# A change to a kernel

A Trainium2 kernel in raw Bass. Each change is traced through the code before it is run; then its result is given, and at the end why.

## The inputs

From the reference program:

~~~python
kernel_name = 'mk_vit_tower_d1_tok_img512_r4_bef040'
~~~

The reference program's inputs, by name, type and shape:

~~~text
x: float32 [128, 3, 224, 224]
L0_tok_W: float32 [128, 2352]
L0_tok_b: float32 [128]
L0_tok_class_token: float32 [1, 128]
L0_tok_pos_embed: float32 [65, 128]
L0_attn_W_ih: float32 [512, 128]
L0_attn_W_hh: float32 [512, 128]
L0_attn_b_ih: float32 [512]
L0_attn_b_hh: float32 [512]
L0_ffn_router_w: float32 [16, 128]
L0_ffn_router_b: float32 [16]
L0_ffn_w1: float32 [16, 512, 128]
L0_ffn_b1: float32 [16, 512]
L0_ffn_w2: float32 [16, 128, 512]
L0_ffn_b2: float32 [16, 128]
~~~

## The kernel

This version passes the check below. Parts that the changes do not touch are left out, as marked.

~~~python
from contextlib import ExitStack
import numpy as np
import concourse.bass as bass
from concourse import mybir
P = 128
B, C, IMG, GRID, HID = 128, 3, 224, 8, 128
PATCH = IMG // GRID
IN_D = C * PATCH * PATCH
T = GRID * GRID + 1
KC = IN_D // P
KREST = IN_D - KC * P
KBIAS = 64
KS = 8
E, FF = 16, 512
FC = FF // P
TOKENS = T * B
HALVES = 2
ROWS = HALVES * P
CAP = TOKENS + ROWS
TILES_B = (2 * TOKENS - E) // ROWS + E
ROW = HID + 2
EPS = 1e-5
W_SCALE = 1024.0
G_SCALE = 256.0
E_SCALE = 256.0
# ... lines 26 to 38 stand in the diff
    c = np.zeros((P, C_END), np.float32)
    c[:, C_ID:C_TRI] = np.eye(P)
    c[:, C_TRI:C_ONE] = np.triu(np.ones((P, P)), 1)
    c[:, C_ONE:C_IOTA] = 1.0
    c[:, C_IOTA:C_EBASE] = np.tile(np.arange(E) - E, UG)
# ... lines 44 to 49 left out
def tower(nc, x, w, w_rest, cls, pos, w_ih, w_hh, b_ih, b_hh, rw, rb, we, b1, b2, const, out):
    F32, F16, I32 = mybir.dt.float32, mybir.dt.float16, mybir.dt.int32
    ALU, ACT, AX = mybir.AluOpType, mybir.ActivationFunctionType, mybir.AxisListType
    ctx = ExitStack()
    with ctx:
        def sb(name, shape, dt=F32):
            return ctx.enter_context(nc.sbuf_tensor(name, shape, dt))
        def sem(name):
            return ctx.enter_context(nc.semaphore(name))
        sent = nc.dram_tensor("sent", [E * CAP + ROWS, ROW], F32, kind="Internal").ap()
        back = nc.dram_tensor("back", [2 * TOKENS, HID], F32, kind="Internal").ap()
        cst = sb("cst", [P, C_END])
        tri16 = sb("tri16", [P, P], F16)
        ones16 = sb("ones16", [P, P], F16)
# ... lines 64 to 77 left out
        late = ex_lo[:, E // 2:E, :, :].rearrange("p e m f -> p (e m f)").bitcast(F32)
# ... lines 79 to 82 left out
        h0 = sb("h0", [P, 4, HID])
        stats = sb("stats", [P, 2, 6])
        mv = sb("mv", [P, 2, 2])
        veps = sb("veps", [P, 2])
# ... lines 87 to 96 left out
        GATE_AT = (1, 0, 4, 2)
# ... lines 98 to 100 left out
        h2 = sb("h2", [HID, 2, B])
# ... lines 102 to 113 left out
        mask16 = sb("mask16", [P, UG, E], F16)
        rank = sb("rank", [P, UG, E])
        second = sb("second", [P, UG])
        gates = sb("gates", [P, 2, T])
        total = sb("total", [P, T])
        tag = sb("tag", [P, T, 2])
# ... lines 120 to 127 stand in the diff
        pad = sb("pad", [P, HALVES, ROW])
        arena = patches[:, :, :, :].rearrange("p q c b -> p (q c b)")
        used = [0]
        def part(words):
            used[0] += words
# ... lines 133 to 139 stand in the diff
        hlo = [part(FC * ROWS // 2).bitcast(F16) for _ in range(4)]
        b2r = part(4 * HID).rearrange("p (a h) -> p a h", a=4)
        bk = [patches[:, i, 0:2 * CT, :] for i in range(NX)]
        bank = [ctx.enter_context(nc.psum_tensor(f"bank{i}", [P, 512], F32)) for i in range(8)]
# ... lines 144 to 155 stand in the diff
        ones_in = sem("ones_in")
        setup_act = sem("setup_act")
        setup_dve = sem("setup_dve")
        x_in = [sem(f"x_in{i}") for i in range(NX)]
        pos_in = [sem(f"pos_in{i}") for i in range(NPOS)]
        hi_done, lo_done, tok_done = sem("hi_done"), sem("lo_done"), sem("tok_done")
        h0_done, xn_done = sem("h0_done"), sem("xn_done")
# ... lines 163 to 165 left out
        gates_ps, gates_done = sem("gates_ps"), sem("gates_done")
        cab_done, c_done = sem("cab_done"), sem("c_done")
        tc_done, h_hi_done, h_done, h_lo_done = sem("tc_done"), sem("h_hi_done"), sem("h_done"), sem("h_lo_done")
        h_ps, h1_done = sem("h_ps"), sem("h1_done")
        yn_done = sem("yn_done")
        yT_ps, yT_done = sem("yT_ps"), sem("yT_done")
        logit_ps = sem("logit_ps")
        r_logits, r_dve, r_rank = sem("r_logits"), sem("r_dve"), sem("r_rank")
        ids_done = sem("ids_done")
# ... lines 175 to 184 stand in the diff
        up_ps, gelu_done, hhi_done, hlo_done = sem("up_ps"), sem("gelu_done"), sem("hhi_done"), sem("hlo_done")
        down_ps, y_done = sem("down_ps"), sem("y_done")
        tagged, dst_done = sem("tagged"), sem("dst_done")
        y_out = [sem(f"y_out{i}") for i in range(NO)]
# ... lines 189 to 191 left out
        out_done = sem("out_done")
        N_FIRST, N_CONST = 6, 3
# ... lines 194 to 206 stand in the diff
        def quick(g):
            return SIZES[g] < UG
        def starting(g):
            return STARTS[g + 1] - 1 + 3
        def ready(g):
            return starting(g) + (2 if quick(g) else 4)
        def send_slots():
            slots, n, room = {}, 0, 0
            for t in range(T):
# ... lines 216 to 218 left out
                if room == 0:
                    n, room = n + 1, (2 if n % 2 else 1) if t >= STARTS[4] else 1
# ... lines 221 to 226 stand in the diff
            there = [k for k, t in ((0, n + 2), (1, n - 1)) if 0 <= t <= T - 1]
            return slice(there[0], there[-1] + 1) if there else None
        def normed(n):
            return (n + 3)
        def rows_of(region, row):
            return region[bass.ds(row, ROWS), :].rearrange("(p a) w -> p a w", a=HALVES)
        def rows_sent(eng, t):
            eng.wait_ge(sent_done[t % NP], (t // NP + 1) * 32)
        def patches_in(eng, t):
            eng.wait_ge(x_in[(t - 1) % NX], ((t - 1) // NX + 1) * 32)
        block = ctx.enter_context(nc.Block())
        @block.sync
        def _(sp):
# ... lines 240 to 253 left out
            def step(n):
                t = n + 6
                if 2 <= t <= T - 1:
                    if t <= NX:
                        sp.wait_ge(ones_in, t)
                    else:
                        sp.wait_ge(tok_done, (t - NX))
                        sp.wait_ge(lo_done, (t - NX))
                    load_patches(t)
                t = n + 4
                if 0 <= t <= T - 1:
                    if t >= NPOS:
                        through(sp, h0_done, t - NPOS)
                    sp.dma_start(posr[:, t % NPOS, :],
                                 pos[bass.ds(t, 1), :].rearrange("a h -> (a h)").partition_broadcast(P)
                                 ).then_inc(pos_in[t % NPOS], 16)
                if n == -3:
                    for dst, src in ((rws[:, :], rw), (rbs[:, :, :], rb.partition_broadcast(P)), (b1s[:, :], b1)):
                        sp.dma_start(dst, src).then_inc(const_in, 16)
                if 0 <= n <= PIECES - 1:
                    if n >= 4:
# ... lines 275 to 293 stand in the diff
                    row = sp.value_load(tabi[0:1, 1, bass.ds(j, 1)], min_val=0, max_val=E * CAP)
# ... lines 295 to 307 stand in the diff
            def load(m):
                q = m % NX
                if m >= NX:
                    through(sp, add_b, m - NX)
# ... lines 312 to 315 left out
            for m in range(steps):
                through(sp, add_b, m)
                sp.dma_start(out[:, m * CT:(m + 1) * CT, :], h1[:, m * CT:(m + 1) * CT, :]).then_inc(out_done, 16)
# ... lines 319 to 322 left out
        def _(act):
# ... lines 324 to 343 left out
            def step(n):
# ... lines 345 to 381 left out
                if 0 <= t <= T - 1:
# ... lines 383 to 385 left out
                    act.activation(xT_hi[:, t % 2, :], ps_T[:, 0:P], ACT.Copy).then_inc(xT_hi_done, 1)
                if 0 <= n <= PIECES - 1:
                    act.wait_ge(ex_in[n % 4], (n // 4 + 1) * 16)
                    flat_hi = ex_hi[:, :, :, :].rearrange("p e m f -> p (e m f)")
# ... lines 390 to 403 stand in the diff
                for i in range(2):
                    cols = slice(i * ROWS, (i + 1) * ROWS)
                    last = act.activation(up[:, cols], up[:, cols], ACT.Gelu,
                                          bias=b1s[:, bass.ds(e * FC + 2 * half + i, 1)], scale=1.0 / E_SCALE)
                last.then_inc(gelu_done, 1)
            def round_off(n, half):
                act.wait_ge(gelu_done, 2 * n + half + 1)
                if n >= 4:
                    through(act, down_ps, n - 4)
                act.activation(hhi[n % 4][:, half * 512:(half + 1) * 512], ps_up(n, half)[:, :],
# ... lines 414 to 419 stand in the diff
                    round_off(n - 1, 1)
# ... lines 421 to 427 stand in the diff
            for m in range(T // CT):
                q = m % NX
# ... lines 430 to 432 left out
                for i in range(CT):
                    t = m * CT + i
                    last = act.activation(bk[q][:, 2 * i + 1, :], bk[q][:, 2 * i + 1, :], ACT.Identity,
                                          scale=gates[:, 1, t:t + 1])
                last.then_inc(scaled_second, 1)
        @block.vector
        def _(dve):
# ... lines 440 to 445 left out
            dve.memset(pad[:, :, :], 0.0).then_inc(setup_dve, 1)
            dve.wait_ge(setup_dve, 1)
            dve.memset(pad[:, :, HID:HID + 1], NO_ROW)
            dve.wait_ge(setup_act, 2)
            dve.scalar_tensor_tensor(wlo[:, :, :].rearrange("p a b -> p (a b)"), ws_raw.rearrange("p a b -> p (a b)"),
# ... lines 451 to 456 stand in the diff
                dve.tensor_tensor(lbias[:, 2, :], lbias[:, 0, :], lbias[:, 1, :], ALU.add).then_inc(setup_dve, 1)
                dve.wait_ge(setup_dve, 3)
                dve.tensor_tensor(lbias[:, 2, :], lbias[:, 2, :], cst[:, C_BSC:C_POW], ALU.mult).then_inc(setup_dve, 1)
                dve.wait_ge(setup_act, 3)
                dve.scalar_tensor_tensor(wih_lo[:, :, :].rearrange("p a b -> p (a b)"),
                                         wih.rearrange("p a b -> p (a b)"), G_SCALE,
                                         wih_hi[:, :, :].rearrange("p a b -> p (a b)"), ALU.mult,
                                         ALU.subtract).then_inc(setup_dve, 1)
                dve.scalar_tensor_tensor(whh_lo[:, :, :].rearrange("p a b -> p (a b)"),
                                         whh.rearrange("p a b -> p (a b)"), 0.5 * G_SCALE,
                                         whh_hi[:, :, :].rearrange("p a b -> p (a b)"), ALU.mult,
                                         ALU.subtract).then_inc(setup_dve, 1)
            def step(n):
# ... lines 470 to 479 left out
                if pre:
                    src0 = h0[:, t0 % 4, :]
                    dve.wait_ge(pos_in[t0 % NPOS], (t0 // NPOS + 1) * 16)
                    if t0 == 0:
                        dve.wait_ge(first_in, 16 * N_FIRST)
                        dve.tensor_tensor(src0, h0[:, 3, :], posr[:, 0, :], ALU.mult).then_inc(h0_done, 1)
                    else:
                        dve.wait_ge(tok_done, t0)
                        dve.scalar_tensor_tensor(src0, ps_tok[t0 % 2][:, 0:HID], 1.0 / W_SCALE,
                                                 posr[:, t0 % NPOS, :], ALU.mult, ALU.mult).then_inc(h0_done, 1)
# ... lines 490 to 496 stand in the diff
                    dve.bn_stats(stats[:, 0, :], src0).then_inc(st1, 1)
                if post:
                    through(dve, h1_done, t1)
                    dve.bn_stats(stats[:, 1, :], src1).then_inc(st2, 1)
                if pre:
                    through(dve, st1, t0)
                    ins = dve.bn_aggr(mv[:, 0, :], stats[:, 0, :])
                if post:
                    through(dve, st2, t1)
                    ins = dve.bn_aggr(mv[:, 1, :], stats[:, 1, :])
# ... lines 507 to 538 left out
                if 1 <= t <= T - 1:
                    q, r = (t - 1) % NX, (t - 1) % 2
                    dve.wait_ge(hi_done, t)
                    dve.tensor_tensor(xlo[r][:, :, :], xraw[q][:, 0:KS, :], xhi[r][:, :, :],
                                      ALU.subtract).then_inc(lo_done, 1)
# ... lines 544 to 548 left out
                for g in range(GROUPS):
                    pieces = (route_first, route_first_mask, route_second, route_second_mask)
                    if quick(g) and 0 <= n - starting(g) <= 1:
                        for route in pieces[2 * (n - starting(g)):2 * (n - starting(g)) + 2]:
# ... lines 553 to 558 stand in the diff
                    self.L = lg[:, t0:t0 + m, :]
                    self.D, self.K, self.L2, self.iota = (
                        a[:, 0:m, :] for a in (below, cand, rest, cst[:, C_IOTA:C_EBASE].rearrange(
# ... lines 562 to 565 left out
                def by(self, ins):
                    ins.then_inc(r_dve, 1)
                    self.count += 1
                def seen(self):
                    dve.wait_ge(r_dve, self.g * R + self.count)
# ... lines 571 to 607 left out
            def route_second_mask(g, t0, m):
                r = Group(g, t0, m, 9)
                r.seen()
                r.mask(1)
                r.by(dve.tensor_tensor(mask16[:, 0:m, :], r.OH[0], r.OH[1], ALU.add))
                assert r.count == R_MASK
# ... lines 614 to 623 stand in the diff
                if g >= 1:
# ... lines 625 to 680 stand in the diff
                dve.tensor_tensor(hlo[n % 4][:, cols], ps_up(n, half)[:, :], hhi[n % 4][:, cols],
                                  ALU.subtract).then_inc(hlo_done, 1)
            def step_b(n):
                j = n + 1
                if 0 <= j <= TILES_B - 1:
# ... lines 686 to 711 stand in the diff
                    dve.scalar_tensor_tensor(dsti[n % NO], xt[n % 4][:, :, HID + 1], tabj[:, 0, n:n + 1],
                                             xt[n % 4][:, :, HID], ALU.not_equal, ALU.add).then_inc(dst_done, 1)
                if 0 <= j <= TILES_B - 1:
                    remainder(j, 1)
                if n == TILES_B // 2:
                    below_most()
            def below_most():
# ... lines 719 to 725 stand in the diff
            dve.reciprocal(gates[:, 0, :], total[:, :]).then_inc(gate_done, 1)
            dve.wait_ge(gate_done, 2)
            dve.tensor_tensor(gates[:, 1, :], top[:, 1, :], gates[:, 0, :], ALU.mult).then_inc(gate_done, 1)
            dve.wait_ge(gate_done, 3)
            for m in range(T // CT):
                q = m % NX
                dve.wait_ge(bk_in[q], 16 * (m // NX + 1))
                for i in range(CT):
                    t = m * CT + i
                    ins = dve.scalar_tensor_tensor(h1[:, t, :], bk[q][:, 2 * i, :], gates[:, 0, t:t + 1],
                                                   h1[:, t, :], ALU.mult, ALU.add)
                ins.then_inc(add_a, 1)
# ... lines 738 to 743 left out
        def _(pool):
            sends = send_slots()
            def step(n):
                piece = n - 1
                if 0 <= piece <= PIECES - 1:
                    through(pool, ex_hi_done, piece)
                    flat_hi = ex_hi[:, :, :, :].rearrange("p e m f -> p (e m f)")
                    flat_lo = ex_lo[:, :, :, :].rearrange("p e m f -> p (e m f)")
                    here = bass.ds(piece * PIECE, PIECE)
                    pool.tensor_tensor(flat_lo[:, here], ex_raw[:, piece % 4, :], flat_hi[:, here],
                                       ALU.subtract).then_inc(ex_lo_done, 1)
                both = norms(n)
                if both:
                    pool.wait_ge(veps_done, normed(n))
                    if n - 1 >= 1:
                        through(pool, yn_done, n - 2)
                    pool.tensor_tensor(rstd[:, both], veps[:, both],
                                       cst[:, C_POW:C_POW + 1].to_broadcast([P, both.stop - both.start]),
                                       ALU.pow).then_inc(rstd_done, 1)
                for g in range(GROUPS):
                    if ready(g) + 1 == n:
                        pool.wait_ge(r_dve, (g + 1) * R)
                        if g >= 4:
                            for k in range(STARTS[g - 4], STARTS[g - 3]):
                                rows_sent(pool, k)
                        m, a = SIZES[g], STARTS[g] % NP
                        pool.tensor_copy(slot_own[:, g % 4, :, 0:m], slotf[:, :, 0:m]).then_inc(ids_done, 1)
                        for k in range(STARTS[g], STARTS[g + 1]):
                            if k >= NP:
                                rows_sent(pool, k - NP)
                        pool.tensor_copy(pay[:, a:a + m, HID:ROW], tag[:, STARTS[g]:STARTS[g + 1], :]
                                         ).then_inc(tagged, 1)
                for t in sends.get(n, ()):
                    g, col = place(t)
                    pool.wait_ge(ids_done, (g + 1))
                    through(pool, tagged, g)
                    through(pool, yn_done, t)
                    for k in range(2):
                        pool.indirect_dma_start(
# ... lines 783 to 797 stand in the diff
            ident = cst[:, C_ID:C_TRI]
            def project(t, a, b):
                bank_of, q, r = ps_tok[t % 2][:, 0:HID], (t - 1) % NX, (t - 1) % 2
                for c in range(a, b):
# ... lines 802 to 806 left out
                    for k, (l, w_) in enumerate(parts):
                        last = pe.matmul(bank_of, l, w_, start=(c == KS and k == 0), stop=(c == KS - 1 and k == 2))
                return last
            def step(n):
                if 0 <= n <= T - 1:
# ... lines 812 to 820 left out
                    for g in range(4):
                        last = pe.matmul(here[:, g * B:(g + 1) * B], whh_hi[:, g, :], h2_lo[:, (n - 1) % 2, :],
                                         start=False, stop=True, skip_group_check=True)
                    last.then_inc(gates_ps, 1)
                t = n - 1
                if 0 <= t <= T - 1:
# ... lines 827 to 836 stand in the diff
                        through(pe, yT_done, t - 1)
                    pe.transpose(ps_T[:, P:2 * P], pay[:, t % NP, 0:HID], ident).then_inc(yT_ps, 1)
                t = n + 1
                if 0 <= t <= T - 1:
# ... lines 841 to 843 left out
                    for g in range(4):
                        for k, (w_, r) in enumerate(((wih_hi, xT_hi), (wih_hi, xT_lo), (wih_lo, xT_hi))):
                            pe.matmul(ps_gate[t % 2][:, g * B:(g + 1) * B], w_[:, g, :], r[:, t % 2, :],
                                      start=(g == 0 and k == 0), stop=False, skip_group_check=True)
                for g in range(GROUPS):
# ... lines 849 to 858 stand in the diff
                if 1 <= t <= T - 1:
# ... lines 860 to 864 left out
                    if t == 1:
                        pe.wait_ge(setup_act, 2)
                        pe.wait_ge(setup_dve, 2)
                    pe.wait_ge(lo_done, t)
                    project(t, 0, KS).then_inc(tok_done, 1)
                t = n + 2
                if 0 <= t <= T - 1:
                    if t == 0:
                        pe.wait_ge(first_in, 16 * N_FIRST)
                        pe.wait_ge(setup_act, 3)
                        pe.wait_ge(setup_dve, 6)
# ... lines 876 to 878 left out
                    pe.transpose(ps_T[:, 0:P], xn[:, t % 2, :], ident).then_inc(xT_ps, 1)
                t = n - 2
                if 0 <= t <= T - 1:
                    through(pe, yT_done, t)
                    g, col = place(t)
                    if t == 0:
# ... lines 885 to 911 stand in the diff
                    x_hi, x_lo = xTs[n % 2][:, 0:ROWS], xTs[n % 2][:, ROWS:2 * ROWS]
# ... lines 913 to 918 stand in the diff
                                w1 = w_[:, bass.ds(e, 1), 0, c * P:(c + 1) * P].rearrange("p a f -> p (a f)")
                                last = pe.matmul(ps_up(n, half)[:, i * ROWS:(i + 1) * ROWS], w1, r,
                                                 start=(k == 0), stop=(k == 2))
                        last.then_inc(up_ps, 1)
                j = n - 2
# ... lines 924 to 941 stand in the diff
    a = {k: np.asarray(v) for k, v in inputs.items()}
    def whole(v):
# ... lines 944 to 947 left out
    w2 = a["L0_ffn_w2"].reshape(E, HID, FC, P).transpose(3, 0, 2, 1)
# ... lines 949 to 973 left out
~~~

## The check

Each version is built for the chip and then run in the instruction-level simulator with its race detector on. The run must end, and the outputs must be finite and agree with the reference within bounds. A version can fail by a data race, a semaphore race, a deadlock, NaN or inf, wrong values, a read of memory that it has not written, or a refusal by the build. The simulator fills memory that was never written with NaN and refuses most reads of bytes that still belong to an earlier tile.

## Change 1, to the kernel above

~~~diff
--- before.py
+++ after.py
@@ -26,13 +26,18 @@
 PIECE = 256
 PIECES = E * 2 * FF // PIECE
 UG = 8
-SIZES = [8] * 5 + [4] * 5 + [3, 2]
+SIZES = [8] * 6 + [6, 4, 4, 3]
+EARLY_GROUPS = 6
+EARLY = 32
+SINGLE = 10
+AHEAD = 64
+assert EARLY <= -(-(2 * P * sum(SIZES[:EARLY_GROUPS]) - E * (ROWS - 1)) // ROWS)
 NX = 4
 NPOS = 4
 NP = 24
 NO_ROW = float(1 << 20)
 CT = 5
-NO = 8
+NO = 12
 C_ID, C_TRI, C_ONE, C_IOTA, C_EBASE, C_TOK, C_BSC, C_POW, C_J = np.cumsum([0, P, P, P, UG * E, E, T, 4, 1]).tolist()
 C_END = C_J + 1
 def constants():
@@ -120,8 +125,9 @@
         count = sb("count", [P, E])
         slotf = sb("slotf", [P, 2, UG])
         slot_own = sb("slot_own", [P, 4, 2, UG], I32)
-        tabs = sb("tabs", [P, 10, E])
+        tabs = sb("tabs", [P, 14, 2 * E])
         tab1 = sb("tab1", [P, 3])
+        tabj = sb("tabj", [P, 2, TILES_B])
         diagonals = sb("diagonals", [P, 2, TILES_B])
         tabi = sb("tabi", [1, 2, TILES_B], I32)
         padi = sb("padi", [1, E], I32)
@@ -133,7 +139,6 @@
             return arena[:, used[0] - words:used[0]]
         xt = [part(HALVES * ROW).rearrange("p (a w) -> p a w", a=HALVES) for _ in range(4)]
         dsti = [part(HALVES).bitcast(I32) for _ in range(NO)]
-        tabj = part(2 * TILES_B).rearrange("p (a j) -> p a j", a=2)
         yo = [part(HALVES * HID).rearrange("p (a h) -> p a h", a=HALVES) for _ in range(NO)]
         xTs = [part(ROWS).bitcast(F16) for _ in range(2)]
         hhi = [part(FC * ROWS // 2).bitcast(F16) for _ in range(4)]
@@ -144,12 +149,23 @@
         ps_tok = bank[0:2]
         ps_gate = bank[2:4]
         ps_T, ps_h, ps_logit, ps_rank = bank[4:8]
-        ps_down = bank[0:2]
+        def ps_hT(t):
+            return ps_h[:, 0:P] if t < T - 1 else ps_T[:, 0:P]
         def ps_logits(a, b):
             return ps_logit[:, a * E:b * E]
-        ps_in = [b[:, 0:ROWS] for b in bank[6:8]]
+        def alternates(j):
+            return j >= SINGLE and j % 2 == 1
+        def previous(j):
+            return max([i for i in range(j) if alternates(i) == alternates(j)], default=None)
+        def ps_in(j):
+            return bank[4 if alternates(j) else 0][:, 0:ROWS]
+        def ps_down(j):
+            return bank[6 if alternates(j) else 1][:, 0:HALVES * HID]
         def ps_up(n, half):
-            return bank[2 + 2 * (n % 2) + half]
+            return bank[(3, 7, 2, 5)[2 * (n % 2) + half]]
+        def ps_ranks(g, a, b):
+            return (ps_rank[:, a * E:b * E] if ready(g) <= AHEAD else ps_logit[:, (UG + a) * E:(UG + b) * E])
+        ps_plan = (ps_rank[:, (UG + 1) * E:], ps_logit[:, (UG + 1) * E:])
         first_in = sem("first_in")
         const_in = sem("const_in")
         w_in, ws_in = sem("w_in"), sem("ws_in")
@@ -175,10 +191,11 @@
         sent_done = [sem(f"sent_done{i}") for i in range(NP)]
         ex_in = [sem(f"ex_in{i}") for i in range(4)]
         ex_hi_done, ex_lo_done = sem("ex_hi_done"), sem("ex_lo_done")
-        plan, plan_diagonals = sem("plan"), sem("plan_diagonals")
-        plan_ps, plan_done = sem("plan_ps"), sem("plan_done")
-        pad_rows = sem("pad_rows")
-        pads_sp, pads_act = sem("pads_sp"), sem("pads_act")
+        tabs_clear = sem("tabs_clear")
+        plan_a, plan_b = sem("plan_a"), sem("plan_b")
+        plan_diagonals, plan_ps, plan_read = sem("plan_diagonals"), sem("plan_ps"), sem("plan_read")
+        early_done, late_done = sem("early_done"), sem("late_done")
+        pad_rows, pads = sem("pad_rows"), sem("pads")
         xt_in = [sem(f"xt_in{i}") for i in range(4)]
         b2_in = [sem(f"b2_in{i}") for i in range(4)]
         in_ps, in_hi, in_done = sem("in_ps"), sem("in_hi"), sem("in_done")
@@ -194,13 +211,19 @@
         R_MASK, R = 12, 16
         GROUPS = len(SIZES)
         STARTS = np.cumsum([0] + SIZES).tolist()
-        LAST_SLOT = T - 1 + 6
-        def slots_a(eng, step, last=LAST_SLOT):
-            for n in range(-5, last + 1):
-                step(n)
-        def slots_b(eng, step):
-            for n in range(-3, TILES_B + 3):
-                step(n)
+        def slots(step, tile, steps_first=False):
+            for n in range(-5, AHEAD + TILES_B + 4):
+                if n <= AHEAD or steps_first:
+                    step(n)
+                if n >= AHEAD - 3:
+                    tile(n - AHEAD)
+                if n > AHEAD and not steps_first:
+                    step(n)
+        def tiles_planned(eng, j):
+            if j == 0:
+                eng.wait_ge(early_done, 2)
+            if j == EARLY:
+                eng.wait_ge(late_done, 2)
         def place(t):
             g = max(i for i in range(GROUPS) if STARTS[i] <= t)
             return g, t - STARTS[g]
@@ -221,6 +244,8 @@
                 slots.setdefault(n, []).append(t)
                 room -= 1
             return slots
+        PLAN_A, PLAN_B = ready(EARLY_GROUPS - 1), ready(GROUPS - 1)
+        assert PLAN_A + 7 <= AHEAD - 3 and PLAN_B + 8 <= AHEAD + EARLY - 3
         def through(eng, s, t):
             eng.wait_ge(s, (t + 1))
         def norms(n):
@@ -275,19 +300,28 @@
                         through(sp, ex_lo_done, n - 4)
                     sp.dma_start(ex_raw[:, n % 4, :], we[:, bass.ds(n * PIECE, PIECE)]
                                  ).then_inc(ex_in[n % 4], 16)
-            slots_a(sp, step)
-            sp.wait_ge(pad_rows, 1)
-            for e in range(0, E, 2):
-                row = sp.value_load(padi[0:1, e:e + 1], min_val=0, max_val=E * CAP - ROWS)
-                sp.dma_start(rows_of(sent, row), pad[:, :, :]).then_inc(pads_sp, 16)
-            for t in range(T - NP, T):
-                rows_sent(sp, t)
-            sp.wait_ge(pads_sp, 16 * E // 2)
-            sp.wait_ge(pads_act, 16 * (E // 2 + 1))
-            sp.wait_ge(plan_done, 1)
+                if n == 10:
+                    sp.wait_ge(setup_dve, 2)
+                    sp.dma_start(rows_of(sent, E * CAP), pad[:, :, :]).then_inc(pads, 16)
+                e = n - PLAN_B - 4
+                if 0 <= e <= E - 1:
+                    if e == 0:
+                        sp.wait_ge(pad_rows, 1)
+                    row = sp.value_load(padi[0:1, e:e + 1], min_val=0, max_val=E * CAP - ROWS)
+                    sp.dma_start(rows_of(sent, row), pad[:, :, :]).then_inc(pads, 16)
             def step_b(n):
                 j = n + 3
                 if 0 <= j <= TILES_B - 1:
+                    if j == 0:
+                        sp.wait_ge(tok_done, (T - 1 - 3))
+                        sp.wait_ge(lo_done, (T - 1 - 3))
+                        for t in range(STARTS[EARLY_GROUPS] - NP, STARTS[EARLY_GROUPS]):
+                            rows_sent(sp, t)
+                    if j == EARLY:
+                        for t in range(T - NP, T):
+                            rows_sent(sp, t)
+                        sp.wait_ge(pads, 16 * (E + 1))
+                    tiles_planned(sp, j)
                     if j >= 4:
                         through(sp, in_ps, j - 4)
                         through(sp, dst_done, j - 4)
@@ -295,13 +329,16 @@
                     sp.dma_start(xt[j % 4], rows_of(sent, row)).then_inc(xt_in[j % 4], 16)
                 j = n + 1
                 if 0 <= j <= TILES_B - 1:
+                    if j == 0:
+                        sp.wait_ge(tok_done, (T - 1))
+                        sp.wait_ge(lo_done, (T - 1))
                     if j >= 4:
                         through(sp, y_done, j - 4)
                     e = sp.value_load(tabi[0:1, 0, bass.ds(j, 1)], min_val=0, max_val=E - 1)
                     sp.dma_start(b2r[:, j % 4, :],
                                  b2[bass.ds(e, 1), :].rearrange("a h -> (a h)").partition_broadcast(P)
                                  ).then_inc(b2_in[j % 4], 16)
-            slots_b(sp, step_b)
+            slots(step, step_b)
             for q in range(NO):
                 sp.wait_ge(y_out[q], 16 * HALVES * len(range(q, TILES_B, NO)))
             steps = T // CT
@@ -390,14 +427,8 @@
                     piece = ex_raw[:, n % 4, :]
                     act.activation(flat_hi[:, bass.ds(n * PIECE, PIECE)], piece, ACT.Copy, scale=E_SCALE)
                     act.activation(piece, piece, ACT.Copy, scale=E_SCALE).then_inc(ex_hi_done, 1)
-            slots_a(act, step)
-            act.activation(tc[:, 0:1], tc[:, 0:1], ACT.Gelu)
-            act.wait_ge(pad_rows, 1)
-            act.dma_start(rows_of(sent, E * CAP), pad[:, :, :]).then_inc(pads_act, 16)
-            for e in range(1, E, 2):
-                row = act.value_load(padi[0:1, e:e + 1], min_val=0, max_val=E * CAP - ROWS)
-                act.dma_start(rows_of(sent, row), pad[:, :, :]).then_inc(pads_act, 16)
-            act.wait_ge(plan_done, 1)
+                if n == T - 1:
+                    act.activation(veps[:, 0:1], cst[:, C_ONE:C_ONE + 1], ACT.Gelu)
             def gelu(n, half, e):
                 act.wait_ge(up_ps, 2 * n + half + 1)
                 up = ps_up(n, half)
@@ -414,6 +445,7 @@
                                ACT.Copy).then_inc(hhi_done, 1)
             def step_b(n):
                 if 0 <= n <= TILES_B - 1:
+                    tiles_planned(act, n)
                     e = act.value_load(tabi[0:1, 0, n:n + 1], min_val=0, max_val=E - 1)
                     gelu(n, 0, e)
                 if 0 <= n - 1 <= TILES_B - 1:
@@ -421,7 +453,7 @@
                 if 0 <= n <= TILES_B - 1:
                     gelu(n, 1, e)
                     round_off(n, 0)
-            slots_b(act, step_b)
+            slots(step, step_b)
             act.wait_ge(under, 2)
             act.activation(lg[:, :, :], lg[:, :, :], ACT.Exp)
             act.activation(top[:, 1, :], top[:, 1, :], ACT.Exp).then_inc(exp_done, 1)
@@ -451,6 +483,7 @@
                                      W_SCALE, whi[:, :, :].rearrange("p a b -> p (a b)"), ALU.mult,
                                      ALU.subtract).then_inc(setup_dve, 1)
             def constants_in():
+                dve.memset(tabs[:, :, :], 0.0).then_inc(tabs_clear, 1)
                 dve.wait_ge(first_in, 16 * N_FIRST)
                 dve.tensor_copy(count[:, :], cst[:, C_EBASE:C_TOK])
                 dve.tensor_copy(tag[:, :, 0], cst[:, C_TOK:C_BSC])
@@ -490,7 +523,7 @@
                 if post:
                     through(dve, h_ps, t1)
                     src1 = h1[:, t1, :]
-                    dve.scalar_tensor_tensor(src1, ps_h[:, 0:P], 0.5, h0[:, t1 % 4, :], ALU.mult,
+                    dve.scalar_tensor_tensor(src1, ps_hT(t1), 0.5, h0[:, t1 % 4, :], ALU.mult,
                                              ALU.add).then_inc(h1_done, 1)
                 if pre:
                     through(dve, h0_done, t0)
@@ -553,6 +586,13 @@
                             route(g, STARTS[g], SIZES[g])
                     elif not quick(g) and 0 <= n - starting(g) <= 3:
                         pieces[n - starting(g)](g, STARTS[g], SIZES[g])
+                if n == PLAN_B:
+                    dve.wait_ge(r_dve, R * GROUPS)
+                    dve.tensor_copy(padi[:, :], count[0:1, :]).then_inc(pad_rows, 1)
+                for late in (False, True):
+                    k = n - (PLAN_B if late else PLAN_A)
+                    if 0 <= k <= 7:
+                        plan_piece(k, late)
             class Group:
                 def __init__(self, g, t0, m, count):
                     self.g, self.m, self.count = g, m, count
@@ -614,10 +654,10 @@
             def route_slots(g, t0, m):
                 r = Group(g, t0, m, R_MASK)
                 dve.wait_ge(r_rank, (g + 1))
-                r.by(dve.tensor_tensor(rank[:, 0:m, :], ps_rank[:, 0:m * E].rearrange("p (t e) -> p t e", e=E),
+                r.by(dve.tensor_tensor(rank[:, 0:m, :], ps_ranks(g, 0, m).rearrange("p (t e) -> p t e", e=E),
                                        count[:, :].unsqueeze(1).to_broadcast([P, m, E]), ALU.add))
                 r.seen()
-                r.by(dve.tensor_tensor(count[:, :], count[:, :], ps_rank[:, m * E:(m + 1) * E], ALU.add))
+                r.by(dve.tensor_tensor(count[:, :], count[:, :], ps_ranks(g, m, m + 1), ALU.add))
                 r.by(dve.tensor_tensor(own[:, :, 0:m, :], rank[:, 0:m, :].unsqueeze(1).to_broadcast([P, 2, m, E]),
                                        oh[:, :, 0:m, :], ALU.mult))
                 r.seen()
@@ -625,56 +665,85 @@
                     dve.wait_ge(ids_done, g)
                 r.by(dve.tensor_reduce(slotf[:, :, 0:m], own[:, :, 0:m, :], AX.X, ALU.add))
                 assert r.count == R
-            slots_a(dve, step)
-            done = [0]
-            def by(ins):
-                ins.then_inc(plan, 1)
-                done[0] += 1
-            def seen():
-                dve.wait_ge(plan, done[0])
-            dve.wait_ge(r_dve, R * GROUPS)
-            dve.tensor_copy(padi[:, :], count[0:1, :]).then_inc(pad_rows, 1)
-            by(dve.tensor_tensor(tabs[:, 0, :], count[:, :], cst[:, C_EBASE:C_TOK], ALU.subtract))
-            seen()
-            whole = [tabs[:, k, :].bitcast(I32) for k in (1, 2)]
-            shift = ROWS.bit_length() - 1
-            by(dve.tensor_scalar(whole[0], tabs[:, 0, :], float(ROWS - 1), None, ALU.add))
-            seen()
-            by(dve.tensor_scalar(whole[1], whole[0], shift, shift, ALU.logical_shift_right, ALU.logical_shift_left))
-            seen()
-            by(dve.tensor_copy(tabs[:, 3, :], whole[1]))
-            seen()
-            length, row = tabs[:, 3, :], 3
-            for k in (1, 2, 4, 8):
-                by(dve.tensor_tensor(tabs[:, row + 1, k:E], tabs[:, row, k:E], tabs[:, row, 0:E - k], ALU.add))
-                by(dve.tensor_copy(tabs[:, row + 1, 0:k], tabs[:, row, 0:k]))
-                seen()
-                row += 1
-            ends, over, over_length = tabs[:, row, :], tabs[:, row + 1, :], tabs[:, row + 2, :]
-            start, expert, before = cst[:, C_J:C_END], tab1[:, 0:1], tab1[:, 1:2]
-            by(dve.tensor_scalar(over, ends, start, None, ALU.is_le))
-            seen()
-            by(dve.tensor_tensor(over_length, over, length, ALU.mult))
-            by(dve.tensor_reduce(expert, over, AX.X, ALU.add))
-            seen()
-            by(dve.tensor_reduce(before, over_length, AX.X, ALU.add))
-            seen()
-            by(dve.tensor_tensor(tab1[:, 2:3], start, before, ALU.subtract))
-            seen()
-            for k, column in enumerate((expert, tab1[:, 2:3])):
-                dve.tensor_scalar(diagonals[:, k, :], cst[:, C_ID:C_ID + TILES_B], column, None,
-                                  ALU.mult).then_inc(plan_diagonals, 1)
-            dve.wait_ge(plan_ps, 1)
-            by(dve.tensor_copy(tabj[:, :, :].rearrange("p a j -> p (a j)"), ps_rank[:, 0:2 * TILES_B]))
-            seen()
-            by(dve.tensor_scalar(tabi[:, 0, :], tabj[0:1, 0, :], float(E - 1), None, ALU.min))
-            by(dve.scalar_tensor_tensor(tabj[0:1, 1, :], tabj[0:1, 0, :], float(CAP), tabj[0:1, 1, :], ALU.mult,
-                                        ALU.add))
-            seen()
-            dve.tensor_scalar(tabi[:, 1, :], tabj[0:1, 1, :], float(E * CAP), None, ALU.min).then_inc(plan_done, 1)
-            dve.tensor_scalar(tabj[:, 0, :], tabj[:, 0, :], float(E - 1), -float(E), ALU.min,
-                              ALU.add).then_inc(plan_done, 1)
-            dve.wait_ge(plan_done, 2)
+            done = {False: 0, True: 0}
+            DATA, LEFT, RIGHT = slice(E // 2, E // 2 + E), slice(E // 2 - 1, E // 2 + E - 1), slice(E // 2 + 1, E // 2 + E + 1)
+            LENGTH, ENDS, OVER, STEPS, CLIPPED, TAKEN, JUMP, JUMP_LATE, BASE_LATE = 0, 4, 5, 6, 7, 8, 9, 10, 11
+            whole = [tabs[:, k, DATA].bitcast(I32) for k in (12, 13)]
+            expert, offset, first_row = (tab1[:, k:k + 1] for k in range(3))
+            def plan_piece(k, late):
+                def by(ins):
+                    ins.then_inc(plan_b if late else plan_a, 1)
+                    done[late] += 1
+                def seen():
+                    dve.wait_ge(plan_b if late else plan_a, done[late])
+                def tab(row, cols=DATA):
+                    return tabs[:, row, cols]
+                m = TILES_B - EARLY if late else EARLY
+                j0 = EARLY if late else 0
+                start = cst[:, C_J:C_END]
+                shift = ROWS.bit_length() - 1
+                if k == 0:
+                    if late:
+                        by(dve.scalar_tensor_tensor(whole[0], count[:, :], float(ROWS - 1), tab(BASE_LATE), ALU.add,
+                                                    ALU.subtract))
+                    else:
+                        dve.wait_ge(r_dve, R * EARLY_GROUPS)
+                        by(dve.tensor_tensor(whole[0], count[:, :], cst[:, C_EBASE:C_TOK], ALU.subtract))
+                    seen()
+                    by(dve.tensor_scalar(whole[1], whole[0], shift, shift, ALU.logical_shift_right,
+                                         ALU.logical_shift_left))
+                    seen()
+                    by(dve.tensor_copy(tab(LENGTH), whole[1]))
+                    seen()
+                if k == 1:
+                    if late:
+                        by(dve.tensor_tensor(tab(JUMP), tab(JUMP_LATE), tab(LENGTH), ALU.subtract))
+                    else:
+                        by(dve.tensor_scalar(tab(JUMP), tab(LENGTH), -1.0, float(CAP), ALU.mult, ALU.add))
+                if k in (1, 2):
+                    for row in (2 * k - 2, 2 * k - 1):
+                        by(dve.tensor_tensor(tab(row + 1), tab(row),
+                                             tab(row, slice(E // 2 - 2 ** row, E // 2 + E - 2 ** row)), ALU.add))
+                        seen()
+                if k == 3:
+                    by(dve.tensor_scalar(tab(OVER), tab(ENDS), start, None, ALU.is_le))
+                    seen()
+                    by(dve.tensor_tensor(tab(STEPS), tab(OVER), tab(JUMP), ALU.mult))
+                    by(dve.tensor_reduce(expert, tab(OVER), AX.X, ALU.add))
+                    seen()
+                if k == 4:
+                    by(dve.tensor_reduce(offset, tab(STEPS), AX.X, ALU.add))
+                    seen()
+                    by(dve.tensor_scalar(first_row, offset, start,
+                                         tabs[:, TAKEN if late else CLIPPED, E // 2 - (0 if late else 1):
+                                              E // 2 + (1 if late else 0)], ALU.add, ALU.add))
+                    seen()
+                if k == 5:
+                    if late:
+                        dve.wait_ge(plan_read, 1)
+                    for a, column in enumerate((expert, first_row)):
+                        dve.tensor_scalar(diagonals[:, a, 0:m], cst[:, C_ID:C_ID + m], column, None,
+                                          ALU.mult).then_inc(plan_diagonals, 1)
+                if k == 6:
+                    dve.wait_ge(plan_ps, 1 + late)
+                    dve.tensor_copy(tabj[:, :, j0:j0 + m],
+                                    ps_plan[late][:, 0:2 * m].rearrange("p (a j) -> p a j", a=2)
+                                    ).then_inc(plan_read, 1)
+                    dve.wait_ge(plan_read, 1 + late)
+                    dve.tensor_scalar(tabi[:, 0, j0:j0 + m], tabj[0:1, 0, j0:j0 + m], float(E - 1), None, ALU.min)
+                    dve.tensor_scalar(tabi[:, 1, j0:j0 + m], tabj[0:1, 1, j0:j0 + m], float(E * CAP), None,
+                                      ALU.min).then_inc(late_done if late else early_done, 1)
+                    dve.tensor_scalar(tabj[:, 0, j0:j0 + m], tabj[:, 0, j0:j0 + m], float(E - 1), -float(E), ALU.min,
+                                      ALU.add).then_inc(late_done if late else early_done, 1)
+                if k == 7 and not late:
+                    by(dve.tensor_scalar(tab(CLIPPED), tab(ENDS), float(EARLY * ROWS), None, ALU.min))
+                    seen()
+                    by(dve.tensor_tensor(tab(TAKEN), tab(CLIPPED), tab(CLIPPED, LEFT), ALU.subtract))
+                    seen()
+                    by(dve.scalar_tensor_tensor(tab(JUMP_LATE), tab(TAKEN, RIGHT), float(CAP), tab(TAKEN), ALU.add,
+                                                ALU.subtract))
+                    by(dve.tensor_tensor(tab(BASE_LATE), cst[:, C_EBASE:C_TOK], tab(TAKEN), ALU.add))
+                    seen()
             def remainder(n, half):
                 dve.wait_ge(hhi_done, 2 * n + half + 1)
                 cols = slice(half * 512, (half + 1) * 512)
@@ -686,26 +755,27 @@
                     through(dve, in_ps, j)
                     if j >= 2:
                         dve.wait_ge(up_ps, 2 * (j - 2) + 2)
-                    dve.tensor_copy(xTs[j % 2][:, 0:ROWS], ps_in[j % 2]).then_inc(in_hi, 1)
+                    dve.tensor_copy(xTs[j % 2][:, 0:ROWS], ps_in(j)).then_inc(in_hi, 1)
                 j = n - 3
                 if 0 <= j <= TILES_B - 1:
                     through(dve, down_ps, j)
                     dve.wait_ge(b2_in[j % 4], (j // 4 + 1) * 16)
                     if j >= NO:
                         dve.wait_ge(y_out[j % NO], j // NO * 16 * HALVES)
-                    dve.scalar_tensor_tensor(yo[j % NO], ps_down[j % 2][:, 0:HALVES * HID].rearrange(
-                                                 "p (a h) -> p a h", a=HALVES), 1.0 / E_SCALE,
+                    dve.scalar_tensor_tensor(yo[j % NO], ps_down(j).rearrange("p (a h) -> p a h", a=HALVES),
+                                             1.0 / E_SCALE,
                                              b2r[:, j % 4, :].unsqueeze(1).to_broadcast([P, HALVES, HID]), ALU.mult,
                                              ALU.add).then_inc(y_done, 1)
                 j = n + 1
                 if 0 <= j <= TILES_B - 1:
                     through(dve, in_hi, j)
-                    dve.tensor_tensor(xTs[j % 2][:, ROWS:2 * ROWS], ps_in[j % 2], xTs[j % 2][:, 0:ROWS],
+                    dve.tensor_tensor(xTs[j % 2][:, ROWS:2 * ROWS], ps_in(j), xTs[j % 2][:, 0:ROWS],
                                       ALU.subtract).then_inc(in_done, 1)
                 j = n - 1
                 if 0 <= j <= TILES_B - 1:
                     remainder(j, 0)
                 if 0 <= n <= TILES_B - 1:
+                    tiles_planned(dve, n)
                     dve.wait_ge(xt_in[n % 4], (n // 4 + 1) * 16)
                     if n >= NO:
                         dve.wait_ge(y_out[n % NO], n // NO * 16 * HALVES)
@@ -719,7 +789,7 @@
                 dve.tensor_tensor(lg[:, :, :], lg[:, :, :], top[:, 0, :].unsqueeze(2).to_broadcast([P, T, E]),
                                   ALU.subtract).then_inc(under, 1)
                 dve.tensor_tensor(top[:, 1, :], top[:, 1, :], top[:, 0, :], ALU.subtract).then_inc(under, 1)
-            slots_b(dve, step_b)
+            slots(step, step_b)
             dve.wait_ge(exp_done, 1)
             dve.tensor_reduce(total[:, :], lg[:, :, :], AX.X, ALU.add).then_inc(gate_done, 1)
             dve.wait_ge(gate_done, 1)
@@ -783,15 +853,16 @@
                             sent, bass.IndirectOffsetOnAxis(ap=slot_own[:, g % 4, k, col:col + 1], axis=0),
                             pay[:, t % NP, :], None, bounds_check=E * CAP - 1, oob_is_err=False
                         ).then_inc(sent_done[t % NP], 16)
-            slots_a(pool, step, max(sends))
-            pool.wait_ge(plan_done, 1)
-            for n in range(TILES_B):
-                through(pool, dst_done, n)
-                through(pool, y_done, n)
-                for k in range(HALVES):
-                    pool.indirect_dma_start(back, bass.IndirectOffsetOnAxis(ap=dsti[n % NO][:, k:k + 1], axis=0),
-                                            yo[n % NO][:, k, :], None, bounds_check=2 * TOKENS - 1,
-                                            oob_is_err=False).then_inc(y_out[n % NO], 16)
+            def step_b(n):
+                j = n - 3
+                if 0 <= j <= TILES_B - 1:
+                    through(pool, dst_done, j)
+                    through(pool, y_done, j)
+                    for k in range(HALVES):
+                        pool.indirect_dma_start(back, bass.IndirectOffsetOnAxis(ap=dsti[j % NO][:, k:k + 1], axis=0),
+                                                yo[j % NO][:, k, :], None, bounds_check=2 * TOKENS - 1,
+                                                oob_is_err=False).then_inc(y_out[j % NO], 16)
+            slots(step, step_b, steps_first=True)
         @block.tensor
         def _(pe):
             pe.wait_ge(setup_act, 1)
@@ -827,10 +898,14 @@
                     through(pe, h_done, t)
                     if t >= 1:
                         through(pe, h1_done, t - 1)
-                    pe.transpose(ps_h[:, 0:P], h2[:, t % 2, :], ident).then_inc(h_ps, 1)
+                    if t == T - 1:
+                        through(pe, yT_done, t - 2)
+                    pe.transpose(ps_hT(t), h2[:, t % 2, :], ident).then_inc(h_ps, 1)
                 t = n - 2
                 if 0 <= t <= T - 1:
                     through(pe, yn_done, t)
+                    if t == T - 2:
+                        through(pe, h1_done, T - 1)
                     if 0 <= t + 3 <= T - 1:
                         through(pe, xT_lo_done, t + 3)
                     if t >= 1:
@@ -849,10 +924,12 @@
                     if ready(g) == n:
                         m = SIZES[g]
                         pe.wait_ge(r_dve, g * R + R_MASK)
-                        pe.matmul(ps_rank[:, 0:m * E], tri16[:, :], mask16[:, 0:m, :], start=True, stop=False,
+                        if n > PLAN_A + 5 and n <= AHEAD:
+                            pe.wait_ge(plan_read, 1)
+                        pe.matmul(ps_ranks(g, 0, m), tri16[:, :], mask16[:, 0:m, :], start=True, stop=False,
                                   skip_group_check=True)
                         for k in range(1, m + 1):
-                            last = pe.matmul(ps_rank[:, k * E:(m + 1) * E], ones16[:, :], mask16[:, 0:m + 1 - k, :],
+                            last = pe.matmul(ps_ranks(g, k, m + 1), ones16[:, :], mask16[:, 0:m + 1 - k, :],
                                              start=False, stop=(k == m), skip_group_check=True)
                         last.then_inc(r_rank, 1)
                 t = n + 3
@@ -885,27 +962,39 @@
                         pe.wait_ge(const_in, 16 * N_CONST)
                     elif col == 0:
                         through(pe, r_logits, g - 1)
+                    for k in range(GROUPS):
+                        if AHEAD < ready(k) <= n:
+                            pe.wait_ge(r_dve, k * R + R_MASK + 2)
                     pe.matmul(ps_logits(col, col + 1), ynT[:, t % 2, :], rws[:, :], start=True,
                               stop=True).then_inc(logit_ps, 1)
-            slots_a(pe, step)
-            pe.wait_ge(plan_diagonals, 2)
-            pe.matmul(ps_rank[:, 0:2 * TILES_B], cst[:, C_ONE:C_IOTA],
-                      diagonals[:, :, :].rearrange("p a j -> p (a j)"), start=True, stop=True).then_inc(plan_ps, 1)
-            pe.wait_ge(plan_done, 1)
-            pe.wait_ge(ex_lo_done, PIECES)
-            pe.wait_ge(gates_done, T)
-            pe.wait_ge(yT_done, T)
+                for late in (False, True):
+                    if n == (PLAN_B if late else PLAN_A) + 5:
+                        m = TILES_B - EARLY if late else EARLY
+                        pe.wait_ge(plan_diagonals, 2 + 2 * late)
+                        for a in range(2):
+                            last = pe.matmul(ps_plan[late][:, a * m:(a + 1) * m], cst[:, C_ONE:C_IOTA],
+                                             diagonals[:, a, 0:m], start=(a == 0), stop=(a == 1),
+                                             skip_group_check=True)
+                        last.then_inc(plan_ps, 1)
             expert = [pe.alloc_register(f"expert{i}") for i in range(4)]
             def step_b(n):
                 j = n + 1
                 if 0 <= j <= TILES_B - 1:
                     pe.wait_ge(xt_in[j % 4], (j // 4 + 1) * 16)
-                    if j >= 2:
-                        through(pe, in_done, j - 2)
+                    if j == 0:
+                        through(pe, h0_done, T - 1)
+                    if previous(j) is not None:
+                        through(pe, in_done, previous(j))
+                    elif j > 0:
+                        through(pe, h1_done, T - 1)
+                        through(pe, yT_done, T - 1)
                     for a in range(HALVES):
-                        last = pe.transpose(ps_in[j % 2][:, a * P:(a + 1) * P], xt[j % 4][:, a, 0:HID], ident)
+                        last = pe.transpose(ps_in(j)[:, a * P:(a + 1) * P], xt[j % 4][:, a, 0:HID], ident)
                     last.then_inc(in_ps, 1)
                 if 0 <= n <= TILES_B - 1:
+                    tiles_planned(pe, n)
+                    if n == 0:
+                        pe.wait_ge(ex_lo_done, PIECES)
                     pe.reg_load(expert[n % 4], tabi[0:1, 0, n:n + 1])
                     e = pe.snap(expert[n % 4], min_val=0, max_val=E - 1)
                     through(pe, in_done, n)
@@ -913,6 +1002,14 @@
                     for half in range(2):
                         if n >= 2:
                             pe.wait_ge(hlo_done, 2 * (n - 2) + half + 1)
+                        elif half == 0:
+                            through(pe, gates_done, T - 2 + n)
+                        elif n == 0:
+                            g = max(k for k in range(GROUPS) if ready(k) <= AHEAD)
+                            pe.wait_ge(r_dve, g * R + R_MASK + 2)
+                            pe.wait_ge(plan_read, 1)
+                        else:
+                            through(pe, h1_done, T - 2)
                         for i in range(2):
                             c = 2 * half + i
                             for k, (w_, r) in enumerate(((ex_hi, x_hi), (ex_hi, x_lo), (ex_lo, x_hi))):
@@ -924,18 +1021,20 @@
                 if 0 <= j <= TILES_B - 1:
                     e = pe.snap(expert[j % 4], min_val=0, max_val=E - 1)
                     pe.wait_ge(hlo_done, 2 * j + 2)
-                    if j >= 2:
-                        through(pe, y_done, j - 2)
+                    if previous(j) is not None:
+                        through(pe, y_done, previous(j))
+                    elif j > 0:
+                        pe.wait_ge(plan_read, 2)
                     for c in range(FC):
                         for k, (h_, w_) in enumerate(((hhi, ex_hi), (hlo, ex_hi), (hhi, ex_lo))):
                             w2 = w_[:, bass.ds(e, 1), 1, c * HID:(c + 1) * HID].rearrange("p a f -> p (a f)")
                             for a in range(HALVES):
                                 h = h_[j % 4][:, c * ROWS + a * P:c * ROWS + (a + 1) * P]
-                                last = pe.matmul(ps_down[j % 2][:, a * HID:(a + 1) * HID], h, w2,
+                                last = pe.matmul(ps_down(j)[:, a * HID:(a + 1) * HID], h, w2,
                                                  start=(c == 0 and k == 0 and a == 0), stop=(c == FC - 1 and k == 2),
                                                  skip_group_check=True)
                     last.then_inc(down_ps, 1)
-            slots_b(pe, step_b)
+            slots(step, step_b)
 def kernel(**inputs):
     import concourse.bacc as bacc
     from concourse.bass_utils import run_bass_kernel_spmd as run
~~~

### Trace

1. Hunks in order.
- Constants: SIZES, EARLY=32, SINGLE=10, AHEAD=64, NO 8→12.
- `tabs` grows to [P,14,32]; `tabj` leaves the arena.
- PSUM: `ps_in` banks 0/4, `ps_down` 1/6, `ps_up` 3,7,2,5, late ranks in bank 6, `ps_plan` in 7/6, last h transpose in 4.
- New semaphores: `tabs_clear`, `plan_a/b`, `plan_read`, `early_done`, `late_done`, `pads`.
- `slots` interleaves steps and tiles; PLAN_A, PLAN_B.
- SP: pad DMAs inside `step`; waits before tiles 0 and 32.
- ACT: dummy Gelu into `veps[:, 0:1]`; pad DMAs gone.
- DVE: `tabs` memset, `ps_hT`, `ps_ranks`, `plan_piece`.
- Pool: scatter becomes `step_b`.
- PE: new waits, two plan matmuls.

2. Numbers. T=65, TILES_B=64+16=80, PIECES=64. STARTS=0,8,…,48,54,58,62,65. ready(5..9)=54,58,62,66,69, so PLAN_A=54 and PLAN_B=69. The asserts give 61≤61, 77≤93 and 32≤ceil(8208/256)=33. All hold.

3. Arena. Words: xt 1040, dsti 24, yo 3072, xTs 512, hhi and hlo 4096, b2r 512, total 9256. The shape of `patches` is left out; 18 chunks plus the KREST chunk give 4·19·128=9728 words, 2432 per slot. Do tiles overwrite live patches? `xt` lies in slot 0, last used by token 61, and SP waits `tok_done` and `lo_done` at 61. `xTs` (slot 1) is written after `in_ps` 1, which PE raises after `through(pe, h0_done, T - 1)`; that `h0` write waited `tok_done` 64. `b2r` waits both counters at 64. `yo`, `hhi` and `hlo` come later in the same chain. No live patch is hit.

4. `tabs_clear` is raised and no printed line waits on it. Is the memset unordered with its first use at slot 54? Right after it, `constants_in` issues the `lbias` add and runs `dve.wait_ge(setup_dve, 3)`, and every `r.seen()` follows. The Trainium skill, "VectorE: DVE Perf Modes", warns that a same-engine read-after-write is unsafe between two consecutive operations. It names a semaphore or one intervening operation as removing the hazard, and both stand between here.

5. Early plan. DATA is columns 8:24 with zero margins. Rows 0→4 add shifts 1,2,4,8, so ENDS is the prefix sum. `first_row` = Σ(CAP−len) + start + CLIPPED[7], and CLIPPED[7]=0. That equals expert·CAP + start − before, the old formula. Lengths round down, and at least 33 full tiles exist by step 2. Each dependent `by` has a `seen()`. Piece 0 waits `r_dve` 96; the call of `route_slots` is left out, and Pool reads its result at `ready(g) + 1`.

6. Late plan. JUMP_LATE[e]=TAKEN[e+1]+CAP−TAKEN[e]; minus len and plus TAKEN[8:9] this telescopes to e·CAP+TAKEN[e]+start−before. Remaining rows are 16640−8192=8448, so tiles ≤ floor((8448+4080)/256)=48=m. For expert 16 the row clips to E·CAP, padded at slot 10. `diagonals` is rewritten only after `plan_read` 1. In piece 6 `tabj[:, 0]` is overwritten after `tabi` read it; that is a write after a read with one DVE operation between. Both pointer scalars of `first_row` are fp32 in SBUF.

7. `sent` in DRAM. Tile 0 waits `rows_sent` for tokens 24..47 (value 64). Tokens 0..23 were awaited by Pool (`rows_sent(pool, k - NP)`) before those sends. Can a later token fill the count of 64? Token t+24 is sent only after Pool saw that count, so no. Early tiles read rows below the slot-54 counts, while later sends and pads land at or above them. Tile 32 waits tokens 41..64 and `pads` 272, the full sum of 17 DMAs issued at slots 10 and 73..88, before slot 93.

8. Bank 7. Ranks of group 6 are written at slot 58 and the early plan at 59, after `plan_diagonals` 2, which DVE issues after its rank reads. Group 7 (slot 62) waits `plan_read` 1. `ps_up(0, 1)` waits `r_dve` 7·16+14 and `plan_read` 1. With `start=(a == 0)` the second plan matmul finds clear bits on disjoint columns and overwrites, the idiom in the Trainium skill, "PSUM — Partial Sum Buffer".

9. Bank 6. Ranks of group 8 (slot 66, columns 128:208) wait its mask count, which follows its logit read. The logit matmul of token 64 in the same slot waits `r_dve` 142. `start=True` clears bits only, so logits 62 and 63 survive. The late plan (columns 144:240, slot 74) follows DVE's group 9 reads. The first `ps_down(11)` waits `plan_read` 2, raised at slot 75.

10. Banks 0–5. `ps_in(0)` and `ps_down(0)` follow `h0_done` 65. Bank 3 waits `gates_done` 64 (token 63), bank 2 waits 65 (token 64), bank 5 waits `h1_done` 64. Token 64's h transpose into bank 4 waits `yT_done` 63; `xT_lo_done` 65 was awaited at t=61. Token 63's y transpose waits `h1_done` 65. `ps_in(11)` waits both counters at 65. `previous` gives 0 for 1, 9 for 10, 10 for 12, 11 for 13 and 77 for 79, the last user of the bank each time.

11. Cycles. SP blocks at slot 61 on `early_done` (DVE slot 60) and on sends up to token 47, before loading pieces 62 and 63. Part of `send_slots` is left out; group 5 starts at 55 and sends 8 tokens at 1 or 2 per slot, ending near 60, before Pool needs piece 62 at slot 63. PE tile 0 waits `ex_lo_done` 64, the first item of Pool step 64. PE tile 1 needs `gates_done` 65; the ACT lines are left out, and `gates_ps` for token 64 comes in PE step 64. With one bank, down(j) waits `y_done` j from DVE tile j+2, which first needs only `in_ps` j+4 from the head of the same PE tile. `ids_done` 9 (Pool 67) precedes DVE slot 69. Every printed wait has an earlier producer.

12. Dummy Gelu. Pool last reads `veps[:, 0]` at slot 62, since `norms(63)` is slice(1,2). ACT has by slot 64 copied `xT_hi` of token 64, whose `xn` depends on that `rstd`, so the write follows the read. Its input `cst` is written, and nothing reads the result.

13. Removed waits. `plan_done` is replaced by `tiles_planned` on SP, ACT, DVE and PE. Pool needs only `dst_done` and `y_done`. The old `gates_done` and `yT_done` waits reappear per bank. SBUF growth is about 1.8 KiB.

14. Weighing. No printed line yields a certain fault. The riskiest new access is PE writing bank 6 while DVE reads ranks there, closed by `pe.wait_ge(r_dve, k * R + R_MASK + 2)`. Next come the unwaited `tabs_clear`, closed in step 4, and the slot timings in lines left out. The version is expected to pass.

Verdict before the run: it passes the check (chance of passing: 70 in 100).

### Result

The version failed with a data race.

~~~text
RaceCondition: Single-core race (core 0)
WRITE(tabj) without proper synchronization with prior op READ(tabj) which is DVE instruction #1150, but this WRITE is only synchronized with DVE instructions through #1149.
Prior Instruction I-10880 : DVE TensorScalarPtr wait:S[plan_read]>=1 out=[dt.int32@tabi_set:[[160, 1], [1, 32]]] in=[dt.float32@tabj_set:[[160, 1], [1, 32]], 15] op0=AluOpType.min reverse0=False op1=AluOpType.bypass reverse1=False apply_transpose=False is_tensor_scalar_addr=False is_scalar_tensor_tensor=False is_tensor_tensor_scan=False negate_second_output=False 
Current Instruction I-10882 : DVE TensorScalarPtr out=[dt.float32@tabj_set:[[160, 128], [1, 32]]] in=[dt.float32@tabj_set:[[160, 128], [1, 32]], 15, -16] op0=AluOpType.min reverse0=False op1=AluOpType.add reverse1=False apply_transpose=False is_tensor_scalar_addr=False is_scalar_tensor_tensor=False is_tensor_tensor_scan=False negate_second_output=False  update:S[early_done]++1
~~~

## Trying a fix

The message sets the write of I-10882 to `tabj[:, 0, 0:32]` against the read of I-10880, DVE instruction #1150, which fills `tabi[:, 0, 0:32]`. I-10880 waits `plan_read` 1 and increments nothing. The `tabi[:, 1]` operation raises `early_done` to 1, but nothing waits on it, so I-10882 is ordered only after #1149. Step 6 saw the pair and wrongly accepted one DVE operation between. The change's piece 6 brought these lines in; the late call repeats them with columns 32:80 and `late_done`. One repair is to make DVE wait for the read. Waiting for the count 1 that the `tabi[:, 1]` operation already gives covers both reads and needs no new increment. Other reused plan tables have a `seen()` or the `plan_ps` wait between.

~~~diff
--- before.py
+++ after.py
@@ -734,4 +734,5 @@
                     dve.tensor_scalar(tabi[:, 1, j0:j0 + m], tabj[0:1, 1, j0:j0 + m], float(E * CAP), None,
                                       ALU.min).then_inc(late_done if late else early_done, 1)
+                    dve.wait_ge(late_done if late else early_done, 1)
                     dve.tensor_scalar(tabj[:, 0, j0:j0 + m], tabj[:, 0, j0:j0 + m], float(E - 1), -float(E), ALU.min,
                                       ALU.add).then_inc(late_done if late else early_done, 1)
~~~

The wait follows the operation that raises the count to 1, so it cannot deadlock, and it orders the overwrite after both `tabi` operations, early and late. The final increment still brings the count to 2 for `tiles_planned`, and it is ordered after the new wait. Values and space are unchanged. The main risk is a second fault that this race hid, in the interleaved PSUM banks, the arena or the late plan, some of which rest on left-out lines. Chance of passing: 77 in 100.

The patched version passed the check.

The run confirms that `early_done` or `late_done` at 1 orders the overwrite after the `tabi` reads and that no other fault showed; the patched version was not run on a chip. The wait supplies real order and cures the fault in both plans. No part of the change is lost.

## Why change 1 failed

The rule that decides comes from the message: for the check, a write after a read on DVE, as in this pair, needs a wait or an explicit drain that covers the read, and queue order with one instruction between does not count. Before the change the read stood in `by(...)`, and a `seen()` came before the overwrite. The Trainium skill, "VectorE: DVE Perf Modes", reports that one intervening DVE operation removed a measured read-after-write hazard; this pair is a write after a read, so harm on a chip is unsettled.

The trace in hindsight. Step 6 reached the pair and closed it with "that is a write after a read with one DVE operation between." It assumed that a remark measured for read-after-write also covers write-after-read and satisfies the race detector.

The printed diff showed the loss. The removed block has `by(dve.tensor_scalar(tabi[:, 0, :], tabj[0:1, 0, :], float(E - 1), None, ALU.min))` and a `seen()` before the overwrite, while the new piece has a bare read and no wait. Step 13, on removed waits, skipped that `seen()`. Step 14 left the pair out of its ranking, and its sentence "No printed line yields a certain fault" was false for the check.

Step 4 leaned partly on the same argument. The unwaited `tabs_clear` stays in the patched version, likely covered by `dve.wait_ge(setup_dve, 3)`, which waits on a later DVE instruction, and not by intervening operations. Step 12 rests partly on lines left out; the patched version keeps the Gelu into `veps[:, 0:1]` and passed, which agrees with that step. The counts of steps 2, 3 and 7 to 9 recount correctly.

To carry over. When a DVE sequence built from `by`/`seen` pairs is rewritten, match every removed `seen()` to the new code. Check that each in-place overwrite in it is ordered after the earlier reader of those bytes, for example by a wait on a semaphore raised by that reader or by a compute instruction that comes after that reader on the same engine, or by an explicit drain.
